# A change to a kernel

A Trainium2 kernel in raw Bass. Each change is traced through the code before it is run; then its result is given, and at the end why.

## The inputs

From the reference program:

~~~python
kernel_name = 'mk_xattn_ffn_d1_seqx_r4_23f5b4'
~~~

The reference program's inputs, by name, type and shape:

~~~text
x: float32 [4, 512, 512]
itok_BxS_13_99985: int32 [4, 512]
ctx_2048: float32 [4, 512, 512]
L0_ffn_w_gate: float32 [2048, 512]
L0_ffn_w_up: float32 [2048, 512]
L0_ffn_w_down: float32 [512, 2048]
L0_ffn_ln_weight: float32 [2048]
~~~

## The kernel

This version passes the check below. Parts that the changes do not touch are left out, as marked.

~~~python
from contextlib import ExitStack
import concourse.bass as bass
from concourse import mybir
ALU = mybir.AluOpType
ACT = mybir.ActivationFunctionType
AXX = mybir.AxisListType.X
F32 = mybir.dt.float32
F16 = mybir.dt.float16
BF16 = mybir.dt.bfloat16
I16 = mybir.dt.int16
I32 = mybir.dt.int32
ABSMAX = bass.bass_isa.ReduceOp.absmax
SUM = bass.bass_isa.ReduceOp.add
P = 128
LN_EPS = 1e-5
RMS_EPS = 1e-6
QUANT_EPS = 1e-5
QMAX = 127.0
# ... lines 19 to 30 left out
):
    T, D = x.shape
    E = experts.shape[0]
    F = w_gate.shape[0]
    KC = D // P
    NT = T // P
    NX = E - 1
    NS = NX + NT
    CPP = T // P
    NC = F // D
# ... lines 41 to 43 left out
    WCH = 2048
    WN = D * F // P // WCH
    assert (T, D, E, F) == (2048, 512, 4, 2048) and experts.shape[1] == D and WN == 4
    ctx = ExitStack()
    with ctx:
# ... lines 49 to 52 left out
        X1 = sb("X1", [P, NT * D], F32)
# ... lines 54 to 77 left out
        wsum = sb("wsum", [P, 3 * WN], F32)
        wtot = sb("wtot", [P, 3 * WN], F32)
        wmean = sb("wmean", [P, 3], F32)
        wscale = sb("wscale", [P, 3], F32)
# ... lines 82 to 133 left out
        lnw = S1[:, 0:F]
        h = S1[:, F:2 * F]
        xi = S1[:, 2 * F:2 * F + D // 2].bitcast(I16)
        xc = S1[:, 2 * F + D:2 * F + 2 * D]
        x_rest = S1[:, 2 * F + 2 * D:].bitcast(BF16)
        qx = [x_rest[:, i * D:(i + 1) * D] for i in range(2)]
        qxT = [x_rest[:, (2 + i) * D:(3 + i) * D].rearrange("p (k t) -> p k t", k=KC) for i in range(2)]
        S0 = STAGE[:, 0:WN * WCH]
        hw = [S0[:, i * F:(i + 1) * F] for i in range(2)]
        qi = S0[:, 2 * F:2 * F + F // 2].bitcast(I16)
        qh = S0[:, 3 * F:4 * F].bitcast(BF16)[:, 0:F]
# ... lines 145 to 147 left out
        res = [CTf[:, F + i * D:F + (i + 1) * D] for i in range(2)]
        junk = CTf[:, F + 2 * D:F + 3 * D].bitcast(BF16)
        g_b = [g_a[:, :], h_a[:, :]]
        oidx = sb("oidx", [P, 2], I32)
        stb = sb("stb", [P, 2, 6], F32)
        mvb = sb("mvb", [P, 2, 2], F32)
        sx = sb("sx", [P, 2, 10], F32)
        sh = sb("sh", [P, 2, 13], F32)
# ... lines 156 to 159 left out
        d_ps, gate_ps, up_ps = bank[0:2], bank[4:6], bank[6:8]
# ... lines 161 to 165 left out
        x_in = [sem(f"x_in{s}") for s in range(NS)]
        w_in = [sem(f"w_in{c}") for c in range(3 * WN)]
        lnw_in = sem("lnw_in")
# ... lines 169 to 198 left out
        y_ok = sem("y_ok")
        added = sem("added")
        merged = sem("merged")
        w_abs = sem("w_abs")
        w_tot = sem("w_tot")
        w_mean = sem("w_mean")
        w_int = sem("w_int")
        w_q = sem("w_q")
        wT_ok = [sem(f"wT_ok{i}") for i in range(2)]
        b_bn = sem("b_bn")
        b_mv = sem("b_mv")
        b_ve = sem("b_ve")
        b_r = sem("b_r")
        b_neg = sem("b_neg")
        b_xc = sem("b_xc")
        b_max = sem("b_max")
        b_inv = sem("b_inv")
        b_f = sem("b_f")
        b_a = sem("b_a")
        b_gu = sem("b_gu")
        b_xi = sem("b_xi")
        b_q = sem("b_q")
        b_qT = [sem(f"b_qT{i}") for i in range(2)]
        gate_ok = sem("gate_ok")
        gu_ok = sem("gu_ok")
        gs_ok = sem("gs_ok")
        hb_ok = sem("hb_ok")
        sq_ok = sem("sq_ok")
        hw_ok = sem("hw_ok")
        hm_ok = sem("hm_ok")
        p_v = sem("p_v")
        p_r = sem("p_r")
        p_rk = sem("p_rk")
        v_m = sem("v_m")
        v_i = sem("v_i")
        v_f = sem("v_f")
        p_a = sem("p_a")
        p_d = sem("p_d")
        qi_ok = sem("qi_ok")
        q_ok = sem("q_ok")
        qT_ok = [sem(f"qT_ok{i}") for i in range(2)]
        d_ok = sem("d_ok")
        res_ok = sem("res_ok")
        oidx_ok = sem("oidx_ok")
        out_ok = [sem(f"out_ok{i}") for i in range(2)]
        stood_apart = sem("stood_apart")
        block = ctx.enter_context(nc.Block())
        def w_chunk(c):
            a = (c % (2 * WN)) * WCH
            return STAGE[:, a:a + WCH]
        def w_dram(c):
            w, j = divmod(c, WN)
# ... lines 251 to 253 left out
        def load(eng, c, parts=range(4)):
            for i in parts:
                if c < 2 * WN:
                    part = slice(i * WCH // D // 4, (i + 1) * WCH // D // 4)
                    to = w_chunk(c).rearrange("p (c h) -> p c h", h=D)[:, part, :]
                    eng.dma_start(to, w_dram(c)[:, part, :]).then_inc(w_in[c], 16)
                else:
                    part = slice(i * WCH // 4, (i + 1) * WCH // 4)
                    eng.dma_start(w_chunk(c)[:, part], w_dram(c)[:, part]).then_inc(w_in[c], 16)
# ... lines 263 to 269 stand in the diff
            return not isinstance(u, int) or 0 <= u < NT
        def past(u, n):
            return not isinstance(u, int) or u >= n
        def col(t, c, n=1):
            return t[:, c:c + n]
        def apart(eng, u):
            if not isinstance(u, int):
                eng.sem_inc(stood_apart, 1)
        @block.sync
        def _(sp):
            sp.dma_start(tok, token_ids.rearrange("(p c) -> p c", p=P)).then_inc(tok_in, 16)
# ... lines 281 to 283 left out
            def slot_xT(s):
                sp.wait_ge(xh_ok, s + 1)
                sp.wait_ge(xl_ok, s + 1)
                if s >= 2:
                    sp.wait_ge(z_ok, s - 1)
                sp.dma_start_transpose(out=xT[s % 2][:, :, :], in_=xhl[s % 2][:, :]).then_inc(xT_ok[s % 2], 16)
            def slot_hT(s):
                sp.wait_ge(hh_ok, s + 1)
                sp.wait_ge(hl_ok, s + 1)
                if s >= 2:
                    sp.wait_ge(y_ok, s - 1)
                sp.dma_start_transpose(out=hT[s % 2][:, :, :], in_=hhl[s % 2][:, :]).then_inc(hT_ok[s % 2], 16)
            def weights_T(c):
                sp.wait_ge(w_q, c + 1)
                if c == 3 * WN - 2:
                    sp.wait_ge(merged, NX)
# ... lines 300 to 302 left out
            def tile_qxT(u, par):
                sp.wait_ge(b_q, u + 1)
                apart(sp, u)
                if past(u, 2):
                    sp.wait_ge(gu_ok, NC * (u - 1))
                    apart(sp, u)
                sp.dma_start_transpose(out=qxT[par], in_=qx[par]).then_inc(b_qT[par], 16)
            def tile_qT(u, par):
                sp.wait_ge(q_ok, u + 1)
                apart(sp, u)
                if past(u, 2):
                    sp.wait_ge(d_ok, u - 1)
                    apart(sp, u)
                else:
                    sp.wait_ge(y_ok, NS)
                sp.dma_start_transpose(out=qT[par], in_=qh).then_inc(qT_ok[par], 16)
            sp.wait_ge(x_in[2], 16)
            load(sp, 0)
            slot_xT(0)
            load(sp, 1)
            slot_xT(1)
            for t in range(NS + 1):
                if t + 2 < NS:
# ... lines 326 to 335 stand in the diff
                if live(u - 1):
                    tile_qT(u - 1, 1 - par)
            for u in range(2):
                step(u, u % 2)
            with sp.Fori(2, NT - 3, 2) as u:
                step(u, 0)
                step(u + 1, 1)
            for u in range(NT - 2, NT + 1):
                step(u, u % 2)
            for i in range(2):
                sp.wait_ge(out_ok[i], 16 * NT // 2)
        @block.gpsimd
        def _(pool):
# ... lines 349 to 361 left out
            def gather(s):
                nc.gpsimd.indirect_dma_start(x_rows(s), None, x,
                                             bass.IndirectOffsetOnAxis(ap=idx[:, s:s + 1], axis=0)
                                             ).then_inc(x_in[s], 16)
            def slot_r(s):
                pool.wait_ge(ln_ve, s + 1)
                if s >= 4:
                    pool.wait_ge(xn_ok, s - 3)
                nc.gpsimd.tensor_tensor(col(rx, s % 4), col(ve, s % 4), half_neg[:, :], ALU.pow).then_inc(ln_r, 1)
            def slot_xl(s):
                pool.wait_ge(xh_ok, s + 1)
                nc.gpsimd.tensor_tensor(xhl[s % 2][:, D:], xn[:, :], xhl[s % 2][:, 0:D], ALU.subtract).then_inc(xl_ok, 1)
            pool.wait_ge(idx_ok, 1)
            gather(0)
            gather(1)
            gather(2)
            pool.wait_ge(nsq_ok, E)
            nc.gpsimd.partition_all_reduce(nsq[:, 4:8], nsq[:, 0:4], P, ABSMAX).then_inc(nmax_ok, 1)
            gather(3)
            gather(4)
            slot_r(0)
            gather(5)
            slot_xl(0)
            slot_r(1)
# ... lines 386 to 410 stand in the diff
                pool.wait_ge(b_r, 2 * u + 1)
                apart(pool, u)
                nc.gpsimd.tensor_scalar(sx[:, par, 2:3], sx[:, par, 1:2], QMAX / QUANT_EPS, 0.0,
                                        ALU.mult, ALU.add).then_inc(b_r, 1)
            def x_steps(u, par):
                pool.wait_ge(b_max, u + 1)
                if past(u, 2):
                    pool.wait_ge(hb_ok, NC * (u - 1))
                apart(pool, u)
                nc.gpsimd.tensor_scalar(sx[:, par, 3:4], sx[:, par, 4:5], sx[:, par, 1:2], QUANT_EPS,
                                        ALU.mult, ALU.max).then_inc(b_a, 1)
                pool.wait_ge(b_a, u + 1)
                apart(pool, u)
                nc.gpsimd.tensor_scalar(sx[:, par, 6:8], wq127[:, 0:2], sx[:, par, 3:4], None,
                                        ALU.mult).then_inc(b_gu, 1)
            def weigh(u, par, c):
                pool.wait_ge(hb_ok, NC * u + c + 1)
                if past(u, 2):
                    pool.wait_ge(qi_ok, u - 1)
                nc.gpsimd.tensor_tensor(hw[par][:, c * D:(c + 1) * D], h[:, c * D:(c + 1) * D],
                                        lnw[:, c * D:(c + 1) * D], ALU.mult).then_inc(hw_ok, 1)
            def h_scalars(u, par):
                s = sh[:, par, :]
                pool.wait_ge(sq_ok, 2 * (u + 1))
                apart(pool, u)
                nc.gpsimd.tensor_scalar(s[:, 2:3], s[:, 0:1], s[:, 1:2], F * RMS_EPS, ALU.add, ALU.add).then_inc(p_v, 1)
                pool.wait_ge(p_v, u + 1)
# ... lines 438 to 440 left out
                nc.gpsimd.tensor_scalar(s[:, 4:5], s[:, 3:4], float(F) ** 0.5 * QMAX / QUANT_EPS, 0.0,
                                        ALU.mult, ALU.add).then_inc(p_rk, 1)
            def h_steps(u, par):
                s = sh[:, par, :]
                pool.wait_ge(v_m, u + 1)
                apart(pool, u)
                nc.gpsimd.tensor_scalar(s[:, 9:10], s[:, 7:8], s[:, 3:4], float(F) ** 0.5, ALU.mult, ALU.mult).then_inc(p_a, 1)
                pool.wait_ge(p_a, 2 * u + 1)
                apart(pool, u)
                nc.gpsimd.tensor_scalar(s[:, 10:11], s[:, 9:10], QUANT_EPS, 0.0, ALU.max, ALU.add).then_inc(p_a, 1)
                pool.wait_ge(p_a, 2 * u + 2)
                if past(u, 2):
                    pool.wait_ge(res_ok, u - 1)
                apart(pool, u)
                nc.gpsimd.tensor_scalar(s[:, 11:12], s[:, 10:11], wq127[:, 2:3], None, ALU.mult).then_inc(p_d, 1)
            def scatter(u, par):
                if past(u, 2):
                    pool.wait_ge(out_ok[par], (u - par) * 8)
                nc.gpsimd.tensor_copy(oidx[:, par:par + 1], idx[:, bass.ds(u + NX, 1)]).then_inc(oidx_ok, 1)
                pool.wait_ge(oidx_ok, u + 1)
                pool.wait_ge(res_ok, u + 1)
# ... lines 462 to 470 stand in the diff
                    h_scalars(u - 1, 1 - par)
                if live(u):
                    weigh(u, par, 0)
                    weigh(u, par, 1)
                if live(u - 1):
                    h_steps(u - 1, 1 - par)
                if live(u):
                    weigh(u, par, 2)
                if live(u + 2):
                    x_scalars(u + 2, par)
                if live(u + 1):
                    x_steps(u + 1, 1 - par)
                if live(u):
                    weigh(u, par, 3)
                if live(u - 3):
                    scatter(u - 3, 1 - par)
# ... lines 487 to 494 left out
        def _(act):
            for n, e in enumerate(EXPERT_ORDER):
# ... lines 497 to 499 left out
                nc.scalar.activation(CTf[:, 0:KC * D], S1[:, e * KC * D:(e + 1) * KC * D], ACT.Square,
                                     accum_out=col(nsq, e)).then_inc(nsq_ok, 1)
            act.wait_ge(scale_ok, 1)
            act.wait_ge(nsq_ok, E)
            def slot_xh(s):
# ... lines 505 to 507 left out
                nc.scalar.activation(xhl[s % 2][:, 0:D], xn[:, :], ACT.Copy).then_inc(xh_ok, 1)
            for g in range(E * KC):
                e, k = EXPERT_ORDER[g // KC], g % KC
                act.wait_ge(ct_ps_ok, g + 1)
                a = e * CE + k * D
                nc.scalar.activation(CT[:, a:a + D], ct_ps[g % NB], ACT.Copy, scale=C_SCALE).then_inc(ct_hi, 1)
                if g in (4, 5):
                    slot_xh(g - 4)
            def load_part(t, part):
                if t in LOAD:
# ... lines 518 to 523 stand in the diff
                    slot_xh(t + 2)
                act.wait_ge(z_ok, t + 1)
                if t:
                    act.wait_ge(h_ok, t)
                nc.scalar.activation(g_a[:, :], z_ps[t % 2], ACT.Silu, scale=Z_SCALE).then_inc(g_ok, 1)
                load_part(t, 1)
                act.wait_ge(h_ok, t + 1)
                if t >= 2:
                    act.wait_ge(hT_ok[t % 2], 16 * (t // 2))
                nc.scalar.activation(hhl[t % 2][:, 0:D], h_a[:, :], ACT.Copy).then_inc(hh_ok, 1)
                load_part(t, 2)
                if t in ABS:
                    c = ABS[t]
                    act.wait_ge(w_in[c], 64)
                    if c:
# ... lines 539 to 579 stand in the diff
                if live(u):
                    act.wait_ge(b_gu, u + 1)
                    silu(u, par, 0)
                if live(u + 1):
                    tile_xi(u + 1, 1 - par)
                if live(u):
                    silu(u, par, 1)
                if live(u - 1):
                    tile_qi(u - 1, 1 - par)
                if live(u):
                    silu(u, par, 2)
                if live(u + 2):
                    tile_xc(u + 2, par)
                if live(u):
                    silu(u, par, 3)
                    square(u, par, 0)
# ... lines 596 to 603 left out
        def _(pe):
# ... lines 605 to 643 left out
            def slot_y(s, par):
                off = pe.value_load(off_i[0:1, bass.ds(s, 1)], min_val=0, max_val=(E - 1) * CE)
                pe.wait_ge(hT_ok[par], 8 * (s - par) + 16)
                if past(s, 2):
                    pe.wait_ge(added, s - 1)
                product(y_ps[par], hT[par], off).then_inc(y_ok, 1)
            for t in range(5):
                if t <= 2:
                    pe.wait_ge(ct_lo, (2 * NB - 1, 2 * NB, E * KC)[t])
                slot_z(t, t % 2)
                if t >= 2:
                    slot_y(t - 2, t % 2)
            with pe.Fori(5, NS - 1, 2) as t:
                slot_z(t, 1)
                slot_y(t - 2, 1)
# ... lines 659 to 665 stand in the diff
                for w, ps, done in ((0, gate_ps, gate_ok), (1, up_ps, gu_ok)):
                    if w == 0 and (past(u, 1) or c >= 2):
                        pe.wait_ge(hb_ok, NC * u + c - 1)
                    block_w = WT[:, w * up0 + c * WCH:w * up0 + (c + 1) * WCH].rearrange(
                        "p (c k i) -> p k c i", c=WCH // D, k=KC)
                    for k in range(KC):
                        last = nc.tensor.matmul(ps[c % 2].rearrange("p (c i) -> p c i", i=P), qxT[par][:, k, :],
                                                block_w[:, k, :, :], start=(k == 0), stop=(k == KC - 1))
                    last.then_inc(done, 1)
            def down(u, par, part):
                if part == 0:
                    pe.wait_ge(qT_ok[par], 8 * (u - par) + 16)
                    if past(u, 2):
                        pe.wait_ge(res_ok, u - 1)
# ... lines 680 to 683 left out
                if part == NC - 1:
                    last.then_inc(d_ok, 1)
            def step(u, par):
                if live(u):
                    gate_up(u, par, 0)
                if live(u - 3):
                    down(u - 3, 1 - par, NC - 1)
                for c in range(1, NC):
                    if live(u):
                        gate_up(u, par, c)
                    if live(u - 2):
                        down(u - 2, par, c - 1)
# ... lines 696 to 703 stand in the diff
            for u in range(2, 4):
                step(u, u % 2)
            with pe.Fori(4, NT - 1, 2) as u:
                step(u, 0)
                step(u + 1, 1)
            for u in range(NT, NT + 3):
                step(u, u % 2)
        @block.vector
        def _(dve):
# ... lines 713 to 735 left out
            src, dst, step = scan[0], scan[1], 1
            while step < CPP:
                link(nc.vector.tensor_tensor(dst[:, :, PAD:], src[:, :, PAD:],
                                             src[:, :, PAD - step:PAD + CPP - step], ALU.add))
                src, dst, step = dst, src, 2 * step
# ... lines 741 to 743 left out
            nc.vector.tensor_scalar(starts[:, 0:NX], cross[:, 4:4 + NX], -1.0, float(T), ALU.mult, ALU.add).then_inc(chain, 1)
            nc.vector.tensor_tensor(pg, src[:, :, PAD - 1:PAD + CPP - 1], bc(cross[:, 0:NX], CPP), ALU.add).then_inc(chain, 1)
# ... lines 746 to 748 left out
            nc.vector.tensor_tensor(val[:, 1:, :], pg, bc(starts[:, 0:NX], CPP), ALU.add).then_inc(chain, 1)
# ... lines 750 to 767 left out
            nc.vector.tensor_tensor(hi_tok, hi_f, bc(tpos, NT), ALU.mult).then_inc(hot_ok, 1)
# ... lines 769 to 793 left out
            nc.vector.tensor_scalar(RR, bits[:, 0:1].bitcast(F32), 2.0**64, None, ALU.mult).then_inc(chain, 1)
# ... lines 795 to 797 left out
            nc.vector.reciprocal(IR, RR).then_inc(chain, 1)
            nc.vector.reciprocal(IB, BB).then_inc(chain, 1)
            done[0] += 2
            dve.wait_ge(chain, done[0])
            nc.vector.tensor_scalar(C_SCALE, IR, 2.0**14, None, ALU.mult).then_inc(chain, 1)
            nc.vector.tensor_scalar(Z_SCALE, RR, 2.0**-14 / XN_SCALE, None, ALU.mult).then_inc(chain, 1)
            nc.vector.tensor_scalar(H_SCALE, RR, IB, 2.0**-9 / XN_SCALE, ALU.mult, ALU.mult).then_inc(chain, 1)
            done[0] += 3
            dve.wait_ge(chain, done[0])
            nc.vector.tensor_scalar(Y_SCALE, RR, BB, 2.0**-19, ALU.mult, ALU.mult).then_inc(scale_ok, 1)
# ... lines 808 to 811 left out
            nc.vector.tensor_scalar(off_i[:, NX:], s1[0:1, :], float(CE), None, ALU.mult).then_inc(off_ok, 1)
            def group_lo(g):
# ... lines 814 to 816 left out
                nc.vector.scalar_tensor_tensor(CT[:, a + KC * D:a + (KC + 1) * D], ct_ps[g % NB], C_SCALE,
                                               CT[:, a:a + D], ALU.mult, ALU.subtract).then_inc(ct_lo, 1)
            def slot_stats(s):
# ... lines 820 to 822 left out
                nc.vector.bn_stats(st[:, s % 2, :], x_rows(s)).then_inc(ln_bn, 1)
# ... lines 824 to 826 left out
                nc.vector.bn_aggr(mv[:, s % 4, :], st[:, s % 2, :]).then_inc(ln_mv, 1)
# ... lines 828 to 830 left out
                nc.vector.tensor_scalar(col(ve, s % 4), mv[:, s % 4, 1:2], LN_EPS, XN_SCALE**-2,
                                        ALU.add, ALU.mult).then_inc(ln_ve, 1)
            def slot_xn(s):
# ... lines 834 to 837 left out
                nc.vector.tensor_scalar(xn[:, :], x_rows(s), mv[:, s % 4, 0:1], col(rx, s % 4),
                                        ALU.subtract, ALU.mult).then_inc(xn_ok, 1)
            def slot_add(s):
                dve.wait_ge(y_ok, s + 1)
                dve.wait_ge(xn_ok, s + 1)
                if s < NX:
                    nc.vector.tensor_scalar(y_extra[s], y_ps[s % 2], col(mask, s), None, ALU.mult).then_inc(added, 1)
                else:
                    nc.vector.scalar_tensor_tensor(x_rows(s), y_ps[s % 2], col(mask, s), x_rows(s),
                                                   ALU.mult, ALU.add).then_inc(added, 1)
# ... lines 848 to 861 left out
            nc.vector.tensor_scalar(hot[:, 0:NX - 1, :], er[:, 1:, :], -1.0, 1.0, ALU.mult, ALU.add).then_inc(chain, 1)
            nc.vector.tensor_tensor(s2, t1[:, 0, :], t1[:, 1, :], ALU.add).then_inc(chain, 1)
            done[0] += 2
            dve.wait_ge(chain, done[0])
            link(nc.vector.tensor_tensor(s2, s2, t1[:, 2, :], ALU.add))
            nc.vector.tensor_scalar(mask[:, NX:], s2, 0.0, Y_SCALE, ALU.is_equal, ALU.mult).then_inc(mask_ok, 1)
            link(nc.vector.tensor_tensor(t1[:, 0:NX - 1, :], t1[:, 0:NX - 1, :], hot[:, 0:NX - 1, :], ALU.mult))
            link(nc.vector.tensor_reduce(xsum[:, 0:NX], t1, AXX, ALU.add))
            nc.vector.tensor_scalar(mask[:, 0:NX], xsum[:, 0:NX], Y_SCALE, None, ALU.mult).then_inc(mask_ok, 1)
            link(nc.vector.tensor_scalar(gt, gt, -1.0, 1.0, ALU.mult, ALU.add))
# ... lines 872 to 878 stand in the diff
                    slot_stats(t + 3)
                if t < NS:
                    dve.wait_ge(g_ok, t + 1)
                    if t:
                        dve.wait_ge(hh_ok, t)
                        dve.wait_ge(hl_ok, t)
                    nc.vector.scalar_tensor_tensor(h_a[:, :], z_ps[t % 2], H_SCALE, g_a[:, :],
                                                   ALU.mult, ALU.mult).then_inc(h_ok, 1)
                if t >= 3:
                    slot_add(t - 3)
                if t < NS:
                    dve.wait_ge(hh_ok, t + 1)
                    nc.vector.tensor_tensor(hhl[t % 2][:, D:], h_a[:, :], hhl[t % 2][:, 0:D], ALU.subtract).then_inc(hl_ok, 1)
                if t - 1 in QUANT:
                    c = QUANT[t - 1]
                    dve.wait_ge(w_int, c + 1)
                    if c >= 2:
                        dve.wait_ge(wT_ok[c % 2], 16 * (c // 2))
                    nc.vector.tensor_scalar(w_tern[c % 2][:, :], w_chunk(c).bitcast(I32), 1.0, -1.0,
                                            ALU.min, ALU.max).then_inc(w_q, 1)
                if t + 1 in QUANT and QUANT[t + 1] % WN == 0:
                    w = QUANT[t + 1] // WN
                    dve.wait_ge(w_tot, w + 1)
                    link(nc.vector.tensor_reduce(col(wmean, w), wtot[:, w * WN:(w + 1) * WN], AXX, ALU.add))
                    link(nc.vector.tensor_scalar(col(wmean, w), col(wmean, w), 1.0 / (D * F), QUANT_EPS,
# ... lines 904 to 910 stand in the diff
                        if b:
                            dve.wait_ge(merged, b)
                        tau = dve.value_load(tau_i[0:1, b:b + 1], min_val=0, max_val=(NT - 1) * D)
# ... lines 914 to 1011 stand in the diff
                if live(u + 2):
                    tile_stats(u + 2, par)
                if live(u - 1):
                    hidden_max(u - 1, 1 - par, 1)
                if live(u + 2):
                    tile_mean(u + 2, par)
                if live(u - 1):
                    hidden_both(u - 1, 1 - par)
                if live(u + 2):
                    tile_var(u + 2, par)
                if live(u - 1):
                    hidden_inv(u - 1, 1 - par)
# ... lines 1024 to 1029 stand in the diff
                    result(u - 3, 1 - par)
                if live(u):
                    hidden(u, par, 2)
                if live(u + 2):
                    tile_max(u + 2, par)
                if live(u - 1):
                    hidden_q(u - 1, 1 - par)
                if live(u + 2):
                    tile_inv(u + 2, par)
                if live(u):
                    hidden(u, par, 3)
                    hidden_max(u, par, 0)
                if live(u + 2):
                    tile_factor(u + 2, par)
            for u in range(4):
                step(u, u % 2)
            with dve.Fori(4, NT - 3, 2) as u:
                step(u, 0)
                step(u + 1, 1)
            for u in range(NT - 2, NT + 3):
                step(u, u % 2)
def kernel(x, itok_BxS_13_99985, ctx_2048, L0_ffn_w_gate, L0_ffn_w_up, L0_ffn_w_down, L0_ffn_ln_weight):
    import numpy as np
    import concourse.bacc as bacc
    from concourse.bass_utils import run_bass_kernel_spmd
# ... lines 1055 to 1071 left out
~~~

## The check

Each version is built for the chip and then run in the instruction-level simulator with its race detector on. The run must end, and the outputs must be finite and agree with the reference within bounds. A version can fail by a data race, a semaphore race, a deadlock, NaN or inf, wrong values, a read of memory that it has not written, or a refusal by the build. The simulator fills memory that was never written with NaN and refuses most reads of bytes that still belong to an earlier tile. The race detector takes semaphore waits and drains, with what follows from them, as order. Queue order serves between TensorE's matmuls and transposes, except in the row-tile case below; on another engine it does not order a compute instruction's write after an earlier compute instruction's read, whatever the distance. It also counts as data races, when nothing orders them, two engines on one PSUM bank and 32-partition quadrant, reads included; two matmuls from different row tiles of one tiling mode into one bank and quadrant; and two Pool instructions in which different Q7 cores both read or both write the same 16 partitions, the cores being counted from each operand's start partition. A wait on an engine's compute instruction covers its earlier compute instructions. Most reads of SBUF or PSUM bytes last written under another tensor's name are refused, padding included.

## Change 1, to the kernel above

~~~diff
--- before.py
+++ after.py
@@ -263,7 +263,7 @@
         def x_rows(s):
             return x_extra[s] if s < NX else X1[:, (s - NX) * D:(s - NX + 1) * D]
         ABS = {1 + c: c for c in range(3 * WN)}
-        QUANT = {5 + c if c < 3 * WN - 2 else NS - 3 * WN + c: c for c in range(3 * WN)}
+        QUANT = {5 + c if c < 3 * WN - 2 else NS - 1 - 3 * WN + c: c for c in range(3 * WN)}
         LOAD = {c - 2: c for c in range(2, 2 * WN)} | {c - WN * 2 + 7: c for c in range(2 * WN, 3 * WN)}
         EXPERT_ORDER = [1, 2, 3, 0]
         def live(u):
@@ -326,10 +326,10 @@
                     slot_xT(t + 2)
                 if t < NS:
                     slot_hT(t)
+                if t == NS - 1:
+                    tile_qxT(0, 0)
                 if t - 1 in QUANT:
                     weights_T(QUANT[t - 1])
-            sp.dma_start(lnw, ln_weight.partition_broadcast(P)).then_inc(lnw_in, 16)
-            tile_qxT(0, 0)
             def step(u, par):
                 if live(u + 1):
                     tile_qxT(u + 1, 1 - par)
@@ -386,25 +386,6 @@
             gather(6)
             slot_xl(1)
             slot_r(2)
-            gathered = [7]
-            for t in range(NS + 1):
-                if t + 3 < NS:
-                    slot_r(t + 3)
-                for _ in range(2 if t < 8 else 0):
-                    if gathered[0] < NS:
-                        gather(gathered[0])
-                        gathered[0] += 1
-                if t + 2 < NS:
-                    slot_xl(t + 2)
-                if t in QUANT:
-                    c = QUANT[t]
-                    pool.wait_ge(w_mean, c // WN + 1)
-                    nc.gpsimd.tensor_scalar(w_chunk(c).bitcast(I32), w_chunk(c), col(wscale, c // WN), 0.0,
-                                            ALU.mult, ALU.add).then_inc(w_int, 1)
-                if t + 1 in QUANT and QUANT[t + 1] % WN == 0:
-                    c = QUANT[t + 1]
-                    pool.wait_ge(w_abs, c + WN)
-                    nc.gpsimd.partition_all_reduce(wtot[:, c:c + WN], wsum[:, c:c + WN], P, SUM).then_inc(w_tot, 1)
             def x_scalars(u, par):
                 pool.wait_ge(b_ve, u + 1)
                 nc.gpsimd.tensor_tensor(sx[:, par, 1:2], sx[:, par, 0:1], half_neg[:, :], ALU.pow).then_inc(b_r, 1)
@@ -462,9 +443,29 @@
                 apart(pool, u)
                 nc.gpsimd.indirect_dma_start(out, bass.IndirectOffsetOnAxis(ap=oidx[:, par:par + 1], axis=0),
                                              res[par], None).then_inc(out_ok[par], 16)
-            x_scalars(0, 0)
-            x_steps(0, 0)
-            x_scalars(1, 1)
+            gathered = [7]
+            for t in range(NS + 1):
+                if t + 3 < NS:
+                    slot_r(t + 3)
+                for _ in range(2 if t < 8 else 0):
+                    if gathered[0] < NS:
+                        gather(gathered[0])
+                        gathered[0] += 1
+                if t + 2 < NS:
+                    slot_xl(t + 2)
+                if t in QUANT:
+                    c = QUANT[t]
+                    pool.wait_ge(w_mean, c // WN + 1)
+                    nc.gpsimd.tensor_scalar(w_chunk(c).bitcast(I32), w_chunk(c), col(wscale, c // WN), 0.0,
+                                            ALU.mult, ALU.add).then_inc(w_int, 1)
+                if t + 1 in QUANT and QUANT[t + 1] % WN == 0:
+                    c = QUANT[t + 1]
+                    pool.wait_ge(w_abs, c + WN)
+                    nc.gpsimd.partition_all_reduce(wtot[:, c:c + WN], wsum[:, c:c + WN], P, SUM).then_inc(w_tot, 1)
+                if t == NS - 2:
+                    x_scalars(0, 0)
+                    x_scalars(1, 1)
+                    x_steps(0, 0)
             pool.wait_ge(lnw_in, 16)
             def step(u, par):
                 if live(u - 1):
@@ -518,6 +519,36 @@
                     if part == 0 and LOAD[t] >= 2 * WN:
                         act.wait_ge(w_q, LOAD[t] - 2 * WN + 1)
                     load(act, LOAD[t], (part,))
+            def tile_xc(u, par):
+                act.wait_ge(b_neg, u + 1)
+                if past(u, 1):
+                    act.wait_ge(b_xi, u)
+                nc.scalar.activation(xc, X1[:, bass.ds(u * D, D)], ACT.Identity, bias=sx[:, par, 5:6]).then_inc(b_xc, 1)
+            def tile_xi(u, par):
+                act.wait_ge(b_f, u + 1)
+                if past(u, 1):
+                    act.wait_ge(b_q, u)
+                nc.scalar.activation(xi, xc, ACT.Copy, scale=sx[:, par, 9:10]).then_inc(b_xi, 1)
+            def silu(u, par, c):
+                act.wait_ge(gate_ok, NC * u + c + 1)
+                if past(u, 1) or c >= 2:
+                    act.wait_ge(hb_ok, NC * u + c - 1)
+                nc.scalar.activation(g_b[c % 2], gate_ps[c % 2], ACT.Silu, scale=sx[:, par, 6:7]).then_inc(gs_ok, 1)
+            def square(u, par, half):
+                if isinstance(u, int) and u == 0:
+                    act.wait_ge(y_ok, NS)
+                act.wait_ge(hb_ok, NC * u + 2 * (half + 1))
+                if past(u, 1) or half:
+                    act.wait_ge(sq_ok, 2 * u + half)
+                if past(u, 2):
+                    act.wait_ge(p_v, u - 1)
+                nc.scalar.activation(junk, h[:, half * F // 2:(half + 1) * F // 2], ACT.Square,
+                                     accum_out=sh[:, par, half:half + 1]).then_inc(sq_ok, 1)
+            def tile_qi(u, par):
+                act.wait_ge(v_f, u + 1)
+                if past(u, 1):
+                    act.wait_ge(q_ok, u)
+                nc.scalar.activation(qi, hw[par], ACT.Copy, scale=sh[:, par, 12:13]).then_inc(qi_ok, 1)
             for t in range(NS):
                 load_part(t, 0)
                 if t + 2 < NS:
@@ -539,41 +570,15 @@
                         act.wait_ge(w_abs, c)
                     nc.scalar.activation(w_junk, w_chunk(c), ACT.Abs, accum_out=col(wsum, c)).then_inc(w_abs, 1)
                 load_part(t, 3)
-            def tile_xc(u, par):
-                act.wait_ge(b_neg, u + 1)
-                if past(u, 1):
-                    act.wait_ge(b_xi, u)
-                nc.scalar.activation(xc, X1[:, bass.ds(u * D, D)], ACT.Identity, bias=sx[:, par, 5:6]).then_inc(b_xc, 1)
-            def tile_xi(u, par):
-                act.wait_ge(b_f, u + 1)
-                if past(u, 1):
-                    act.wait_ge(b_q, u)
-                nc.scalar.activation(xi, xc, ACT.Copy, scale=sx[:, par, 9:10]).then_inc(b_xi, 1)
-            def silu(u, par, c):
-                act.wait_ge(gate_ok, NC * u + c + 1)
-                if past(u, 1) or c >= 2:
-                    act.wait_ge(hb_ok, NC * u + c - 1)
-                nc.scalar.activation(g_b[c % 2], gate_ps[c % 2], ACT.Silu, scale=sx[:, par, 6:7]).then_inc(gs_ok, 1)
-            def square(u, par, half):
-                act.wait_ge(hb_ok, NC * u + 2 * (half + 1))
-                if past(u, 1) or half:
-                    act.wait_ge(sq_ok, 2 * u + half)
-                if past(u, 2):
-                    act.wait_ge(p_v, u - 1)
-                nc.scalar.activation(junk, h[:, half * F // 2:(half + 1) * F // 2], ACT.Square,
-                                     accum_out=sh[:, par, half:half + 1]).then_inc(sq_ok, 1)
-            def tile_qi(u, par):
-                act.wait_ge(v_f, u + 1)
-                if past(u, 1):
-                    act.wait_ge(q_ok, u)
-                nc.scalar.activation(qi, hw[par], ACT.Copy, scale=sh[:, par, 12:13]).then_inc(qi_ok, 1)
+                if t == NS - 5:
+                    act.wait_ge(w_q, 2 * WN)
+                    act.dma_start(lnw, ln_weight.partition_broadcast(P)).then_inc(lnw_in, 16)
+                if t == NS - 2:
+                    tile_xc(0, 0)
+                    tile_xi(0, 0)
+                    tile_xc(1, 1)
             act.wait_ge(hl_ok, NS)
             act.wait_ge(hh_ok, NS)
-            tile_xc(0, 0)
-            tile_xi(0, 0)
-            tile_xc(1, 1)
-            act.wait_ge(y_ok, NS)
-            act.wait_ge(w_q, 3 * WN)
             def step(u, par):
                 if live(u - 1):
                     square(u - 1, 1 - par, 1)
@@ -659,7 +664,6 @@
                 slot_z(t + 1, 0)
                 slot_y(t - 1, 0)
             slot_y(NS - 2, 1)
-            slot_y(NS - 1, 0)
             def gate_up(u, par, c):
                 if c == 0:
                     pe.wait_ge(b_qT[par], 8 * (u - par) + 16)
@@ -696,8 +700,12 @@
             for i in range(2):
                 pe.wait_ge(wT_ok[i], 16 * WN)
             pe.wait_ge(w_abs, 3 * WN)
-            for u in range(2):
-                step(u, u)
+            gate_up(0, 0, 0)
+            gate_up(0, 0, 1)
+            slot_y(NS - 1, 0)
+            gate_up(0, 0, 2)
+            gate_up(0, 0, 3)
+            step(1, 1)
             for i in range(2):
                 pe.wait_ge(wT_ok[i], 16 * 3 * WN // 2)
             pe.wait_ge(added, NS)
@@ -872,7 +880,84 @@
             link(nc.vector.tensor_reduce(xsum[:, NX:], gt[:, :, 1:NT], AXX, ALU.add))
             link(nc.vector.tensor_scalar(tau_i[:, :], xsum[0:1, NX:], float(D), None, ALU.mult))
             dve.wait_ge(mask_ok, 2)
-            for t in range(NS + 3):
+            def tile_stats(u, par):
+                if past(u, 2):
+                    dve.wait_ge(b_mv, u - 1)
+                nc.vector.bn_stats(stb[:, par, :], X1[:, bass.ds(u * D, D)]).then_inc(b_bn, 1)
+            def tile_mean(u, par):
+                dve.wait_ge(b_bn, u + 1)
+                if past(u, 2):
+                    dve.wait_ge(b_xc, u - 1)
+                apart(dve, u)
+                nc.vector.bn_aggr(mvb[:, par, :], stb[:, par, :]).then_inc(b_mv, 1)
+            def tile_var(u, par):
+                dve.wait_ge(b_mv, u + 1)
+                if past(u, 2):
+                    dve.wait_ge(b_r, 2 * (u - 1))
+                nc.vector.tensor_scalar(sx[:, par, 5:6], mvb[:, par, 0:1], -1.0, None, ALU.mult).then_inc(b_neg, 1)
+                nc.vector.tensor_scalar(sx[:, par, 0:1], mvb[:, par, 1:2], LN_EPS, None, ALU.add).then_inc(b_ve, 1)
+            def tile_max(u, par):
+                dve.wait_ge(b_xc, u + 1)
+                if past(u, 2):
+                    dve.wait_ge(b_a, u - 1)
+                nc.vector.tensor_reduce(sx[:, par, 4:5], xc, AXX, ALU.max, apply_absolute_value=True).then_inc(b_max, 1)
+            def tile_inv(u, par):
+                dve.wait_ge(b_max, u + 1)
+                nc.vector.reciprocal(sx[:, par, 8:9], sx[:, par, 4:5]).then_inc(b_inv, 1)
+            def tile_factor(u, par):
+                dve.wait_ge(b_inv, u + 1)
+                dve.wait_ge(b_r, 2 * (u + 1))
+                nc.vector.tensor_scalar(sx[:, par, 9:10], sx[:, par, 8:9], QMAX, sx[:, par, 2:3],
+                                        ALU.mult, ALU.min).then_inc(b_f, 1)
+            def tile_qx(u, par):
+                dve.wait_ge(b_xi, u + 1)
+                if past(u, 2):
+                    dve.wait_ge(b_qT[par], 8 * (u - par))
+                nc.vector.tensor_copy(qx[par], xi).then_inc(b_q, 1)
+            def hidden(u, par, c):
+                dve.wait_ge(gs_ok, NC * u + c + 1)
+                dve.wait_ge(gu_ok, NC * u + c + 1)
+                if past(u, 1):
+                    dve.wait_ge(sq_ok, 2 * u - 1 + c // 2)
+                    dve.wait_ge(hw_ok, NC * (u - 1) + c + 1)
+                nc.vector.scalar_tensor_tensor(h[:, c * D:(c + 1) * D], up_ps[c % 2], sx[:, par, 7:8], g_b[c % 2],
+                                               ALU.mult, ALU.mult).then_inc(hb_ok, 1)
+            def hidden_max(u, par, half):
+                dve.wait_ge(hw_ok, NC * u + 2 * (half + 1))
+                if past(u, 2):
+                    dve.wait_ge(v_m, u - 1)
+                nc.vector.tensor_reduce(sh[:, par, 5 + half:6 + half], hw[par][:, half * F // 2:(half + 1) * F // 2],
+                                        AXX, ALU.max, apply_absolute_value=True).then_inc(hm_ok, 1)
+            def hidden_both(u, par):
+                s = sh[:, par, :]
+                dve.wait_ge(hm_ok, 2 * (u + 1))
+                if past(u, 2):
+                    dve.wait_ge(p_a, 2 * (u - 1))
+                nc.vector.tensor_tensor(s[:, 7:8], s[:, 5:6], s[:, 6:7], ALU.max).then_inc(v_m, 1)
+            def hidden_inv(u, par):
+                s = sh[:, par, :]
+                dve.wait_ge(v_m, u + 1)
+                nc.vector.reciprocal(s[:, 8:9], s[:, 7:8]).then_inc(v_i, 1)
+            def hidden_factor(u, par):
+                s = sh[:, par, :]
+                dve.wait_ge(v_i, u + 1)
+                dve.wait_ge(p_rk, u + 1)
+                nc.vector.tensor_scalar(s[:, 12:13], s[:, 8:9], QMAX, s[:, 4:5], ALU.mult, ALU.min).then_inc(v_f, 1)
+            def hidden_q(u, par):
+                dve.wait_ge(qi_ok, u + 1)
+                if past(u, 1):
+                    dve.wait_ge(qT_ok[1 - par], 8 * (u + par))
+                nc.vector.tensor_copy(qh, qi).then_inc(q_ok, 1)
+            def result(u, par):
+                dve.wait_ge(d_ok, u + 1)
+                dve.wait_ge(p_d, u + 1)
+                if past(u, 2):
+                    dve.wait_ge(out_ok[par], 8 * (u - par))
+                nc.vector.scalar_tensor_tensor(res[par], d_ps[par], sh[:, par, 11:12], X1[:, bass.ds(u * D, D)],
+                                               ALU.mult, ALU.add).then_inc(res_ok, 1)
+            dve.wait_ge(added, NS)
+            dve.wait_ge(w_q, 2 * WN)
+            for t in range(NS + 2):
                 if t + 2 < NS:
                     slot_xn(t + 2)
                 if t + 3 < NS:
@@ -904,7 +989,7 @@
                                                  ALU.mult, ALU.max))
                     link(nc.vector.tensor_scalar(col(wq127, w), col(wmean, w), 1.0 / QMAX, None, ALU.mult))
                     nc.vector.reciprocal(col(wscale, w), col(wmean, w)).then_inc(w_mean, 1)
-                if t == NS - 2:
+                if t == NS - 3:
                     dve.wait_ge(xn_ok, NS)
                     dve.wait_ge(added, t - 2)
                     for b in range(NX):
@@ -914,98 +999,21 @@
                         tile = X1[:, bass.ds(tau, D)]
                         nc.vector.tensor_tensor(tile, tile, y_extra[b], ALU.add).then_inc(merged, 1)
                     dve.wait_ge(merged, NX)
-            def tile_stats(u, par):
-                if past(u, 2):
-                    dve.wait_ge(b_mv, u - 1)
-                nc.vector.bn_stats(stb[:, par, :], X1[:, bass.ds(u * D, D)]).then_inc(b_bn, 1)
-            def tile_mean(u, par):
-                dve.wait_ge(b_bn, u + 1)
-                if past(u, 2):
-                    dve.wait_ge(b_xc, u - 1)
-                apart(dve, u)
-                nc.vector.bn_aggr(mvb[:, par, :], stb[:, par, :]).then_inc(b_mv, 1)
-            def tile_var(u, par):
-                dve.wait_ge(b_mv, u + 1)
-                if past(u, 2):
-                    dve.wait_ge(b_r, 2 * (u - 1))
-                nc.vector.tensor_scalar(sx[:, par, 5:6], mvb[:, par, 0:1], -1.0, None, ALU.mult).then_inc(b_neg, 1)
-                nc.vector.tensor_scalar(sx[:, par, 0:1], mvb[:, par, 1:2], LN_EPS, None, ALU.add).then_inc(b_ve, 1)
-            def tile_max(u, par):
-                dve.wait_ge(b_xc, u + 1)
-                if past(u, 2):
-                    dve.wait_ge(b_a, u - 1)
-                nc.vector.tensor_reduce(sx[:, par, 4:5], xc, AXX, ALU.max, apply_absolute_value=True).then_inc(b_max, 1)
-            def tile_inv(u, par):
-                dve.wait_ge(b_max, u + 1)
-                nc.vector.reciprocal(sx[:, par, 8:9], sx[:, par, 4:5]).then_inc(b_inv, 1)
-            def tile_factor(u, par):
-                dve.wait_ge(b_inv, u + 1)
-                dve.wait_ge(b_r, 2 * (u + 1))
-                nc.vector.tensor_scalar(sx[:, par, 9:10], sx[:, par, 8:9], QMAX, sx[:, par, 2:3],
-                                        ALU.mult, ALU.min).then_inc(b_f, 1)
-            def tile_qx(u, par):
-                dve.wait_ge(b_xi, u + 1)
-                if past(u, 2):
-                    dve.wait_ge(b_qT[par], 8 * (u - par))
-                nc.vector.tensor_copy(qx[par], xi).then_inc(b_q, 1)
-            def hidden(u, par, c):
-                dve.wait_ge(gs_ok, NC * u + c + 1)
-                dve.wait_ge(gu_ok, NC * u + c + 1)
-                if past(u, 1):
-                    dve.wait_ge(sq_ok, 2 * u - 1 + c // 2)
-                    dve.wait_ge(hw_ok, NC * (u - 1) + c + 1)
-                nc.vector.scalar_tensor_tensor(h[:, c * D:(c + 1) * D], up_ps[c % 2], sx[:, par, 7:8], g_b[c % 2],
-                                               ALU.mult, ALU.mult).then_inc(hb_ok, 1)
-            def hidden_max(u, par, half):
-                dve.wait_ge(hw_ok, NC * u + 2 * (half + 1))
-                if past(u, 2):
-                    dve.wait_ge(v_m, u - 1)
-                nc.vector.tensor_reduce(sh[:, par, 5 + half:6 + half], hw[par][:, half * F // 2:(half + 1) * F // 2],
-                                        AXX, ALU.max, apply_absolute_value=True).then_inc(hm_ok, 1)
-            def hidden_both(u, par):
-                s = sh[:, par, :]
-                dve.wait_ge(hm_ok, 2 * (u + 1))
-                if past(u, 2):
-                    dve.wait_ge(p_a, 2 * (u - 1))
-                nc.vector.tensor_tensor(s[:, 7:8], s[:, 5:6], s[:, 6:7], ALU.max).then_inc(v_m, 1)
-            def hidden_inv(u, par):
-                s = sh[:, par, :]
-                dve.wait_ge(v_m, u + 1)
-                nc.vector.reciprocal(s[:, 8:9], s[:, 7:8]).then_inc(v_i, 1)
-            def hidden_factor(u, par):
-                s = sh[:, par, :]
-                dve.wait_ge(v_i, u + 1)
-                dve.wait_ge(p_rk, u + 1)
-                nc.vector.tensor_scalar(s[:, 12:13], s[:, 8:9], QMAX, s[:, 4:5], ALU.mult, ALU.min).then_inc(v_f, 1)
-            def hidden_q(u, par):
-                dve.wait_ge(qi_ok, u + 1)
-                if past(u, 1):
-                    dve.wait_ge(qT_ok[1 - par], 8 * (u + par))
-                nc.vector.tensor_copy(qh, qi).then_inc(q_ok, 1)
-            def result(u, par):
-                dve.wait_ge(d_ok, u + 1)
-                dve.wait_ge(p_d, u + 1)
-                if past(u, 2):
-                    dve.wait_ge(out_ok[par], 8 * (u - par))
-                nc.vector.scalar_tensor_tensor(res[par], d_ps[par], sh[:, par, 11:12], X1[:, bass.ds(u * D, D)],
-                                               ALU.mult, ALU.add).then_inc(res_ok, 1)
-            dve.wait_ge(added, NS)
-            dve.wait_ge(w_q, 2 * WN)
-            tile_stats(0, 0)
-            tile_stats(1, 1)
-            tile_mean(0, 0)
-            tile_mean(1, 1)
-            tile_var(0, 0)
-            tile_var(1, 1)
-            tile_max(0, 0)
-            tile_inv(0, 0)
-            tile_factor(0, 0)
-            tile_qx(0, 0)
-            tile_max(1, 1)
-            tile_inv(1, 1)
-            tile_factor(1, 1)
-            dve.wait_ge(w_q, 3 * WN)
-            dve.wait_ge(y_ok, NS)
+                if t == NS - 2:
+                    tile_stats(0, 0)
+                    tile_stats(1, 1)
+                    tile_mean(0, 0)
+                    tile_mean(1, 1)
+                    tile_var(0, 0)
+                    tile_var(1, 1)
+                    tile_max(0, 0)
+                    tile_inv(0, 0)
+                    tile_factor(0, 0)
+                if t == NS - 1:
+                    tile_qx(0, 0)
+                    tile_max(1, 1)
+                    tile_inv(1, 1)
+                    tile_factor(1, 1)
             def step(u, par):
                 if live(u):
                     hidden(u, par, 0)
@@ -1024,6 +1032,8 @@
                     hidden_factor(u - 1, 1 - par)
                 if live(u):
                     hidden(u, par, 1)
+                if isinstance(u, int) and u == 0:
+                    slot_add(NS - 1)
                 if live(u + 1):
                     tile_qx(u + 1, 1 - par)
                 if live(u - 3):
~~~

### Trace

1. The hunks in order.
 - Common: `QUANT` for the last two chunks (c = 10, 11) moves one step earlier, from `NS - 3 * WN + c` to `NS - 1 - 3 * WN + c`.
 - SP: `tile_qxT(0, 0)` moves into the slot loop at t = NS - 1. The `lnw` load leaves SP.
 - Pool, two hunks: the slot loop moves below the tile helpers, and `x_scalars(0,0)`, `x_scalars(1,1)`, `x_steps(0,0)` run at t = NS - 2 (`sx`, `b_r`, `b_a`, `b_gu`).
 - Act, two hunks: helpers move above the slot loop; `square` gains a `y_ok` wait; the `lnw` load is issued at t = NS - 5 after `w_q >= 2 * WN`; `tile_xc`/`tile_xi` run at t = NS - 2; the waits `y_ok, NS` and `w_q, 3 * WN` go.
 - PE, two hunks: `slot_y(NS - 1, 0)` moves between `gate_up(0, 0, 1)` and `gate_up(0, 0, 2)`.
 - DVE, four hunks: helpers move above the slot loop together with `dve.wait_ge(added, NS)` and `dve.wait_ge(w_q, 2 * WN)`; the loop becomes `range(NS + 2)`; the merge moves to t = NS - 3; first-tile work runs at t = NS - 2 and NS - 1; `slot_add(NS - 1)` goes into `step(0, 0)`.

2. Constants: T = 2048, so NT = 16; E = 4, so NX = 3 and NS = 19; WN = 4, NC = 4. Old `QUANT`: c = 0..9 at keys 5..14, c = 10, 11 at 17, 18. New keys for c = 10, 11 are 19 - 1 - 12 + 10 = 16 and 17. No key collides with 5..14.

3. DVE loop range. The old loop `range(NS + 3)` = 0..21 ran `slot_add(t - 3)` for slots 0..18. The new one, 0..20, runs slots 0..17, and `slot_add(18)` sits in `step(0, 0)` after `hidden(u, par, 1)`. `QUANT[t - 1]` last fires at t = 18. All 19 adds and 12 quantizations are still emitted, each once. The totals close: `added` can reach 19 and `w_q` 12, if the engine gets there.

4. The placement of the two waits on DVE. The new text, directly after `def result`, is:
 `dve.wait_ge(added, NS)`
 `dve.wait_ge(w_q, 2 * WN)`
 `for t in range(NS + 2):`
 Both stand at the indentation of the block body, the same as the `for`, and not inside a `def`. They are issued once, before trip t = 0. Question: who has raised `added` to 19 by then?

5. Increments of `added`. They are the two branches of `slot_add`: `...ALU.mult).then_inc(added, 1)` for s < NX, and the `scalar_tensor_tensor(...)` `.then_inc(added, 1)` otherwise. Both are `nc.vector` instructions. Their printed callers are `if t >= 3: slot_add(t - 3)` inside the loop and `slot_add(NS - 1)` in `step(0, 0)`. Both come after the wait in DVE's own stream. PE only waits on it, in `slot_y` and before its later steps.

6. Could lines left out before the loop (848 to 861) supply the adds? `slot_add(s)` begins with `dve.wait_ge(y_ok, s + 1)`. `y_ok` comes from PE's `slot_y`, which waits on `hT_ok`. SP's `slot_hT` raises that after `hh_ok` and `hl_ok`. `hh_ok` follows Act's `act.wait_ge(h_ok, t + 1)`, and `h_ok` is raised by DVE's `scalar_tensor_tensor(h_a...)` inside the slot loop, for each t. So even the first add needs loop trip t = 0. The last needs `h_ok` = 19, from t = 18. An earlier unseen call could not complete either.

7. `w_q` likewise: its increment is DVE's `tensor_scalar(w_tern[c % 2]...)` `.then_inc(w_q, 1)` under `if t - 1 in QUANT`, first at t = 6. The second wait, for 8, also stands before its only printed producer. In the old order both waits followed the whole loop, so they were met by completed work; the move reversed that.

8. What the others do. DVE stops at `added >= 19` with `added` at 0. PE may finish `slot_z` products up to its double buffering, and Act may do `g_ok` for t = 0, then waits at `act.wait_ge(h_ok, t + 1)` = 1. SP blocks in `slot_hT(0)` on `hh_ok >= 1`. Pool blocks once `slot_r` needs a `ln_ve` that the DVE loop has not made. Nothing outside DVE can release DVE, so the block never ends.

9. Could a race or bad value appear first? Before the stop, DVE runs the unchanged prologue, SP, Pool and Act issue unchanged loads, gathers and the first slots. Pool's prologue up to `slot_r(2)` is unchanged, and moving function definitions emits nothing. The new accesses (`lnw` load at t = 14, `tile_xc(0, 0)` at t = 17, `gate_up(0, 0, 0)`) all lie past Act's stall at t = 0 or PE's waits on `wT_ok`, which needs `w_q`. None is reached.

10. Remaining places, briefly. Act's `lnw` load overlays `S1[:, 0:F]`, where chunk data lived; it waits `w_q >= 8`, and at t = 14 DVE's chunk 7 (key 12, quantized at t = 13) is not blocked by it. In PE, `slot_y(18, 0)` waits `added >= 18`, from DVE trip t = 20, before `step(0, 0)`. PE's `gate_up(0, 0, 0)` and `gate_up(0, 0, 1)` precede it and need only b_qT, the waits on `wT_ok` and `w_abs` before them, and two free bank pairs, so this order has no cycle of its own. `slot_add(18)` after `hidden(0, 0, 1)` needs `y_ok = 19`, issued by PE after `gate_up(0, 0, 1)`: also consistent. Whether banks of `y_ps` are apart from `gate_ps`/`up_ps` rests on omitted lines, and is not reached.

11. Weighing: the one fault met first is certain on every schedule. DVE waits for 19 of its own additions before issuing the first, and the whole slot pipeline depends on DVE's loop. The forecast is a hang at `dve.wait_ge(added, NS)`, with Act, SP, PE and Pool stalled behind it.

Verdict before the run: it deadlocks (chance of passing: 2 in 100).

### Result

The version deadlocked.

~~~text
DeadlockException: Deadlock detected!
simulate(): machine quiescent with 6 timeline(s) still parked — deadlock:
  Core 0: DVE waits for an instruction of its own.
  The program has branches, so an instruction said to be still to come may never run.
  Core 0: DVE is stuck at I-3160 (EventSemaphore, just before kernel.py:846): added (Sem170) is 0 and must be >= 19. DVE I-3231 (TensorScalarPtr, kernel.py:852) would add 1, but comes 42 instructions after this wait, on the same engine; 18 more instructions would add to it.
  Core 0: SP is stuck at I-74 (EventSemaphore, just before kernel.py:289): xh_ok (Sem158) is 2 and must be >= 3. ACT I-959 (Activation, kernel.py:509) would add 1, but comes 1 instruction after I-958, where ACT is stuck; 16 more instructions would add to it.
  Core 0: PE is stuck at I-1753 (EventSemaphore, just before kernel.py:639): xT_ok0 (Sem160) is 16 and must be >= 32. SP I-75 (DmaTransposeAnt, kernel.py:289) would add 16, but comes 1 instruction after I-74, where SP is stuck; 8 more instructions would add to it.
  Core 0: PL is stuck at I-354 (TensorTensor, kernel.py:370): ln_ve (Sem155) is 3 and must be >= 4. DVE I-3169 (TensorScalarPtr, kernel.py:839) would add 1, but comes 6 instructions after I-3160, where DVE is stuck; 15 more instructions would add to it.
  Core 0: ACT is stuck at I-958 (EventSemaphore, just before kernel.py:509): xn_ok (Sem157) is 2 and must be >= 3. DVE I-3162 (TensorScalarPtr, kernel.py:846) would add 1, but comes 2 instructions after I-3160, where DVE is stuck; 16 more instructions would add to it.
~~~

## Trying a fix

Steps 4 to 7 found it. `added` (Sem170) is 0 and must be >= 19, while I-3231, 42 instructions later on DVE, is its next increment. At t = NS - 2, 15 adds and 8 quantizations have been issued, so the moved waits ask for those counts there.

~~~diff
--- before.py
+++ after.py
@@ -956,6 +956,4 @@
                 nc.vector.scalar_tensor_tensor(res[par], d_ps[par], sh[:, par, 11:12], X1[:, bass.ds(u * D, D)],
                                                ALU.mult, ALU.add).then_inc(res_ok, 1)
-            dve.wait_ge(added, NS)
-            dve.wait_ge(w_q, 2 * WN)
             for t in range(NS + 2):
                 if t + 2 < NS:
@@ -1001,4 +999,6 @@
                     dve.wait_ge(merged, NX)
                 if t == NS - 2:
+                    dve.wait_ge(added, t - 2)
+                    dve.wait_ge(w_q, 2 * WN)
                     tile_stats(0, 0)
                     tile_stats(1, 1)
~~~

At t = 17, DVE has issued `slot_add(14)` and chunks through c = 10, so waits for 15 and 8 can end. Tiles 0 and 1 are slots 3 and 4, and the merge is complete. `slot_add(18)` stays in `step(0, 0)`, where PE has passed `slot_y(18, 0)`. The risk is a fault that the early stop hid: an overlay or a PSUM bank fixed in left-out lines. The printed order otherwise closes, so a pass is more likely than not. Chance of passing: 77 in 100.

The patched version passed the check.

The run confirms that DVE gets past both waits and that the check then finds no second fault; the patched version was not run on a chip. In the cause, "15 adds and 8 quantizations have been issued" is false of the second: with c = 10 at t = 17 there are 11, and 8 is reached at t = 13. The patch cures the fault and keeps the overlap. Its wait for `slot_add(14)` is more than tiles 0 and 1, slots 3 and 4, need.

## Why change 1 failed

The rule comes from the code and the message: an engine that waits for an increment found only later in its own stream stops for ever. Before the change both waits followed the whole slot loop, so work already issued met them. Now the loop ends with slot 17 added, and slot 18 follows in `step(0, 0)`.

A chip would hang too: the Trainium skill's page on debugging hangs names unsatisfiable semaphore waits as a cause.

The trace in hindsight. The forecast was right. Steps 4 and 5 decided it. Step 8 is false on Act, "Act may do `g_ok` for t = 0, then waits at `act.wait_ge(h_ok, t + 1)`": Act stops earlier, on `xn_ok` for slot 2. It is also false on SP, "blocks in `slot_hT(0)` on `hh_ok >= 1`": SP waits for `xh_ok` in `slot_xT(2)`. Its Pool claim holds. Step 10 is false in "waits `added >= 18`, from DVE trip t = 20": `slot_y(18, 0)` waits for 18 - 1 = 17, met in trip t = 19. The `y_ps` bank doubt rested on left-out lines; the failing run does not settle it, but the patched version, with the same PE order, does for the checker.

To carry over. When a block of helpers is moved above a loop, list the bare waits that travel with it. For each, check that its full count can be reached without anything that the waiting engine issues after it: that engine's own increments must stand before the wait, and those of another engine must not depend on its later work.
